# Software pipelining across batch trips: first head pair's scores, next-x transposes and values/gate projections moved to other points, with the bank and semaphore bookkeeping that follows

A Trainium2 kernel in raw Bass, reviewed for correctness before it was run.

## The reference

~~~python
import numpy as np
import jax
import jax.numpy as jnp
def _softmax(x, axis=-1):
    return jax.nn.softmax(x, axis=axis)
def _gelu(x):
    return jax.nn.gelu(x, approximate=True)
def _silu(x):
    return jax.nn.silu(x)
def _sigmoid(x):
    return jax.nn.sigmoid(x)
def _layernorm(x, axis=-1, eps=1e-05):
    m = jnp.mean(x, axis=axis, keepdims=True)
    v = jnp.var(x, axis=axis, keepdims=True)
    return (x - m) / jnp.sqrt(v + eps)
def _scatter_add(tgt, idx, src, axis=0):
    return tgt.at[idx].add(src)
def _segment_sum(src, seg, n):
    return jax.ops.segment_sum(src, seg, n)
kernel_name = 'mk_decoder_postln_d1_seqx_r4_112c3c'
def setup_inputs(seed: int=0):
    np.random.seed(seed)
    _w = jnp.asarray
    def _rec_inputs():
        import jax
        import jax.numpy as jnp
        _rk = jax.random.key(seed)
        x = 7.22e-05 + 1 * jax.random.normal(jax.random.fold_in(_rk, 1), (8, 512, 256), jnp.float32)
        _lenS = 512 - jax.random.randint(jax.random.fold_in(_rk, 7), (8,), 0, max(1, 512 // 4) + 1, jnp.int32)
        _lenS2 = 512 - jax.random.randint(jax.random.fold_in(_rk, 8), (8,), 0, max(1, 512 // 4) + 1, jnp.int32)
        _ctx_1024P = jax.random.normal(jax.random.fold_in(_rk, 11), (8, 16, 256), jnp.float32)
        _ctx_1024c = jax.random.dirichlet(jax.random.fold_in(_rk, 511), 0.3 * jnp.ones((16,), jnp.float32), (8, 512))
        _ctx_1024t = jnp.einsum('bsk,bkd->bsd', _ctx_1024c, _ctx_1024P)
        _ctx_1024t = _ctx_1024t * jax.lax.rsqrt(jnp.mean(jnp.square(_ctx_1024t)) + 1e-12) * 0.953939
        ctx_1024 = 4.13588e-05 + 0.999923 * (_ctx_1024t + 0.3 * jax.random.normal(jax.random.fold_in(_rk, 611), (8, 512, 256), jnp.float32))
        return (x, ctx_1024)
    x, ctx_1024 = _rec_inputs()
    def _L0_attn_setup():
        import jax, jax.numpy as jnp
        import numpy as np
        B, T, DIM = (2, 256, 256)
        H, D = (16, 64)
        key = jax.random.key(seed)
        k1, k2, k3, k4 = jax.random.split(key, 4)
        s = DIM ** (-0.5)
        return {'x': jax.random.normal(k1, (B, T, DIM), jnp.float32), 'w_qkv': jax.random.normal(k2, (DIM, 3 * H * D), jnp.float32) * s, 'w_gate': jax.random.normal(k3, (DIM, H * D), jnp.float32) * s, 'w_out': jax.random.normal(k4, (H * D, DIM), jnp.float32) * s}
    _L0_attn_all = _L0_attn_setup()
    _L0_attn_in = {k: v for k, v in _L0_attn_all.items() if k in ('w_qkv', 'w_gate', 'w_out')}
    del _L0_attn_all
    def _L0_xattn_setup():
        import jax, jax.numpy as jnp
        import numpy as np
        D_MODEL = 256
        NUM_HEADS = 16
        key = jax.random.key(seed)
        ks = jax.random.split(key, 11)
        B, T, D = (4, 512, D_MODEL)
        scale = 1.0 / np.sqrt(D)
        inp = {'q': jax.random.normal(ks[0], (B, T, D), jnp.float32), 'k': jax.random.normal(ks[1], (B, T, D), jnp.float32), 'v': jax.random.normal(ks[2], (B, T, D), jnp.float32), 'W_q': jax.random.normal(ks[3], (D, D), jnp.float32) * scale, 'b_q': jnp.zeros((D,), jnp.float32), 'W_k': jax.random.normal(ks[4], (D, D), jnp.float32) * scale, 'b_k': jnp.zeros((D,), jnp.float32), 'W_v': jax.random.normal(ks[5], (D, D), jnp.float32) * scale, 'b_v': jnp.zeros((D,), jnp.float32), 'W_o': jax.random.normal(ks[6], (D, D), jnp.float32) * scale, 'b_o': jnp.zeros((D,), jnp.float32)}
        return inp
    _L0_xattn_all = _L0_xattn_setup()
    _L0_xattn_in = {k: v for k, v in _L0_xattn_all.items() if k in ('W_q', 'b_q', 'W_k', 'b_k', 'W_v', 'b_v', 'W_o', 'b_o')}
    del _L0_xattn_all
    def _L0_ffn_setup():
        import jax, jax.numpy as jnp
        import numpy as np
        B, N, D = (4, 512, 256)
        SPARSITY = 0.01
        key = jax.random.key(seed)
        k1, k2, k3 = jax.random.split(key, 3)
        x = jax.random.normal(k1, (B, N, D), dtype=jnp.float32)
        spatial = jax.random.normal(k2, (D, D), dtype=jnp.float32) * 0.02
        freq = jnp.fft.fft(spatial, axis=-1)
        k = int(D * SPARSITY)
        mag = jnp.abs(freq)
        kth = jax.lax.top_k(mag, k)[0][:, -1:]
        w_sparse = jnp.where(mag >= kth, freq, 0.0 + 0j)
        bias = jax.random.normal(k3, (D,), dtype=jnp.float32) * 0.01
        return {'x': x, 'w_freq_real': jnp.real(w_sparse).astype(jnp.float32), 'w_freq_imag': jnp.imag(w_sparse).astype(jnp.float32), 'bias': bias}
    _L0_ffn_all = _L0_ffn_setup()
    _L0_ffn_in = {k: v for k, v in _L0_ffn_all.items() if k in ('w_freq_real', 'w_freq_imag', 'bias')}
    del _L0_ffn_all
    return {'x': x, 'ctx_1024': ctx_1024, 'L0_attn_w_qkv': _L0_attn_in['w_qkv'], 'L0_attn_w_gate': _L0_attn_in['w_gate'], 'L0_attn_w_out': _L0_attn_in['w_out'], 'L0_xattn_W_q': _L0_xattn_in['W_q'], 'L0_xattn_b_q': _L0_xattn_in['b_q'], 'L0_xattn_W_k': _L0_xattn_in['W_k'], 'L0_xattn_b_k': _L0_xattn_in['b_k'], 'L0_xattn_W_v': _L0_xattn_in['W_v'], 'L0_xattn_b_v': _L0_xattn_in['b_v'], 'L0_xattn_W_o': _L0_xattn_in['W_o'], 'L0_xattn_b_o': _L0_xattn_in['b_o'], 'L0_ffn_w_freq_real': _L0_ffn_in['w_freq_real'], 'L0_ffn_w_freq_imag': _L0_ffn_in['w_freq_imag'], 'L0_ffn_bias': _L0_ffn_in['bias']}
def reference(x, ctx_1024, L0_attn_w_qkv, L0_attn_w_gate, L0_attn_w_out, L0_xattn_W_q, L0_xattn_b_q, L0_xattn_W_k, L0_xattn_b_k, L0_xattn_W_v, L0_xattn_b_v, L0_xattn_W_o, L0_xattn_b_o, L0_ffn_w_freq_real, L0_ffn_w_freq_imag, L0_ffn_bias):
    import jax
    import jax.numpy as jnp
    def _L0_attn_ref(x, w_qkv, w_gate, w_out):
        import jax, jax.numpy as jnp
        import numpy as np
        B, T, DIM = (2, 256, 256)
        H, D = (16, 64)
        b, t, c = x.shape
        qkv = (x @ w_qkv).reshape(b, t, 3, H, D)
        q, k, v = (qkv[:, :, 0], qkv[:, :, 1], qkv[:, :, 2])
        gate = jax.nn.sigmoid((x @ w_gate).reshape(b, t, H, D))
        q = jax.nn.elu(q) + 1.0
        k = jax.nn.elu(k) + 1.0
        k_cum = jnp.cumsum(k, axis=1)
        kv = jnp.cumsum(k[..., None, :] * v[..., :, None], axis=1)
        numerator = jnp.einsum('bthj,bthij->bthi', q, kv)
        denominator = jnp.einsum('bthj,bthj->bth', q, k_cum)
        out = numerator / (denominator[..., None] + 1e-06)
        out = out * gate
        return out.reshape(b, t, H * D) @ w_out
    def _L0_xattn_ref(q, k, v, W_q, b_q, W_k, b_k, W_v, b_v, W_o, b_o):
        import jax, jax.numpy as jnp
        import numpy as np
        D_MODEL = 256
        NUM_HEADS = 16
        B, T, D = q.shape
        H = NUM_HEADS
        hd = D // H
        def split_heads(x):
            return x.reshape(B, T, H, hd).transpose(0, 2, 1, 3)
        qh = split_heads(q @ W_q + b_q)
        kh = split_heads(k @ W_k + b_k)
        vh = split_heads(v @ W_v + b_v)
        score = jnp.einsum('bhqd,bhkd->bhqk', qh, kh) / jnp.sqrt(jnp.float32(hd))
        attn = jax.nn.softmax(score, axis=-1)
        out = jnp.einsum('bhqk,bhkd->bhqd', attn, vh)
        out = out.transpose(0, 2, 1, 3).reshape(B, T, D)
        return out @ W_o + b_o
    def _L0_ffn_ref(x, w_freq_real, w_freq_imag, bias):
        import jax, jax.numpy as jnp
        import numpy as np
        B, N, D = (4, 512, 256)
        SPARSITY = 0.01
        w = jax.lax.complex(w_freq_real, w_freq_imag)
        x_freq = jnp.fft.fft(x, axis=-1)
        y_freq = jnp.einsum('bnd,do->bno', x_freq, w)
        y = jnp.real(jnp.fft.ifft(y_freq, axis=-1))
        return y + bias
    x = _layernorm(x + _L0_attn_ref(x, L0_attn_w_qkv, L0_attn_w_gate, L0_attn_w_out), axis=-1)
    x = _layernorm(x + _L0_xattn_ref(x, ctx_1024, ctx_1024, L0_xattn_W_q, L0_xattn_b_q, L0_xattn_W_k, L0_xattn_b_k, L0_xattn_W_v, L0_xattn_b_v, L0_xattn_W_o, L0_xattn_b_o), axis=-1)
    x = _layernorm(x + _L0_ffn_ref(x, L0_ffn_w_freq_real, L0_ffn_w_freq_imag, L0_ffn_bias), axis=-1)
    return x
_drawn_inputs = setup_inputs
def setup_inputs(seed=0):
    import zlib
    import numpy as np
    out = dict(_drawn_inputs(seed))
    spreads = {'L0_xattn_b_q': (0.0, 0.44),
     'L0_xattn_b_k': (0.0, 0.8),
     'L0_xattn_b_v': (0.0, 0.1),
     'L0_xattn_b_o': (0.0, 0.1)}
    factors = {'L0_ffn_bias': 6.943}
    for name, (base, spread) in spreads.items():
        noise = np.random.default_rng([zlib.crc32(name.encode()), seed]).standard_normal(out[name].shape)
        drawn = base * np.exp(spread * noise) if base else spread * noise
        out[name] = jnp.asarray(drawn.astype(out[name].dtype))
    for name, factor in factors.items():
        out[name] = (out[name] * factor).astype(out[name].dtype)
    return out
~~~

## The kernel before

This version passed the check below.

Parts that the change does not touch are left out, as marked.

~~~python
from contextlib import ExitStack
import concourse.bass as bass
from concourse import mybir
ALU = mybir.AluOpType
ACT = mybir.ActivationFunctionType
F32 = mybir.dt.float32
F32R = mybir.dt.float32r
BF16 = mybir.dt.bfloat16
I32 = mybir.dt.int32
X = mybir.AxisListType.X
P = 128
EPS_LN = 1e-5
EPS_DEN = 1e-6
RSQRT_SEED = 0x5F3759DF
TERMS = [(0, 0), (0, 1), (0, 2), (1, 0), (1, 1), (2, 0)]
def decoder_kernel(nc, x, ctx, w_qkv, w_gate, w_out, W_q, b_q, W_k, b_k, W_v, b_v, W_o, b_o,
                   w_re, w_im, f_bias, consts, dft, out):
    B, T, C = x.shape
    H = 16
    D = w_gate.shape[1] // H
    HD = C // H
    NT = T // P
    NC = C // P
    PAIRS = H // 2
    V1 = D + 1
    QUERY_SCALE = float(HD) ** -0.5
    assert (T, C, D, HD) == (512, 256, 64, 16)
    with ExitStack() as stack:
        def sb(name, shape, dt=F32):
            return stack.enter_context(nc.sbuf_tensor(name, shape, dt))
        def sem(name):
            return stack.enter_context(nc.semaphore(name))
# ... lines 33 to 60 left out
        ARENA = 34 * 256
# ... lines 62 to 95 left out
        staged_parts = nc.dram_tensor("staged_parts", [2, H, len(TERMS), HD, T], BF16).ap()
        T0, T1, PJ0, PJ1, S0, S1, OA, OB = BANKS = ["T0", "T1", "PJ0", "PJ1", "S0", "S1", "OA", "OB"]
        ps = {b: stack.enter_context(nc.psum_tensor("ps_" + b, [P, 512], F32)) for b in BANKS}
        TB, PJ, SB, OBANK, FOUR = [T0, T1], [PJ0, PJ1], [S0, S1], [OA, OB], [T0, T1, PJ0, PJ1]
        full_act = {b: sem("full_act_" + b) for b in BANKS}
        full_dve = {b: sem("full_dve_" + b) for b in [PJ0, PJ1, S0, S1, OA, OB]}
        handed = {b: sem("handed_" + b) for b in FOUR}
        evacuated = {b: sem("evacuated_" + b) for b in BANKS}
        elu_halves = sem("elu_halves")
        state_ready = sem("state_ready")
        og_ready = sem("og_ready")
        x1_ready = sem("x1_ready")
        x2_ready = sem("x2_ready")
# ... lines 109 to 154 left out
        w_spec = xw[:].rearrange("p (s k) c -> p s k c", s=2)
        table = v2[:].rearrange("p a b c -> p (a b c)")[:, 0:3 * NC * C].rearrange("p (s k c) -> p s k c", s=3, k=NC)
        specT = raw[2][:, 0:NT * C].rearrange("p (s k c) -> p s k c", s=2, k=NC)
        STEPS = [(g, kt) for g in range(4) for kt in range(NT)]
        AHEAD = 28
        TURN_STEPS = {4 * g + 5: g for g in range(3)}
        VALUES_AFTER = {-2: (0, 0), -1: (0, 1), 5: (0, 2), 10: (0, 3), 16: (1, 0), 21: (1, 1)}
        KEY_RING = [T0, T1, PJ0]
        QUERY_RING = [S0, S1, PJ1]
        TAIL = 10
        MAXIMA_AFTER = {16 * g + 18: g for g in range(3)}
        LAST_MAXIMA = ((64 - AHEAD) // 4, 1)
        def query_bank(i):
# ... lines 168 to 176 left out
        def _(sp):
# ... lines 178 to 187 left out
            sp.dma_start(ident_mask[:], consts).then_inc(ident_landed, 16)
            sp.dma_start(land[:], x[0].rearrange("(t p) c -> p t c", p=P)).then_inc(x_landed, 16)
            for n, loads in enumerate(sources):
                if n >= 4:
# ... lines 192 to 195 left out
                if n == 3:
# ... lines 197 to 201 left out
                    for dst, src in ((bq_col, b_q), (bk_col, b_k)):
                        sp.dma_start(dst[:], src.rearrange("(m p) -> p m", p=P),
                                     allow_slow_non_contiguous=True).then_inc(consts_landed, 16)
            with sp.Fori(0, B) as b:
                sp.wait_ge(x_consumed, 1)
                sp.sem_inc(x_consumed, -1)
                sp.dma_start(land[:], ctx[bass.ds(b, 1)].rearrange("o (t p) c -> p (o t) c", p=P)).then_inc(ctx_landed, 16)
                sp.wait_ge(ctx_consumed, 1)
                sp.sem_inc(ctx_consumed, -1)
                sp.dma_start(land[:], x[bass.ds((b + 1) % B, 1)].rearrange("o (t p) c -> p (o t) c", p=P)).then_inc(x_landed, 16)
                def stage(side, m, part):
                    sp.wait_ge(parts_made[side][part], m + 1)
# ... lines 214 to 301 left out
        def _(pe):
            uses = dict.fromkeys(BANKS, 0)
            def take_back(*others):
                for s, n in others:
                    pe.wait_ge(s, n)
                    pe.sem_inc(s, -n)
                for bank in BANKS:
                    if uses[bank]:
                        pe.wait_ge(evacuated[bank], uses[bank] + (bank in PJ))
                        pe.sem_inc(evacuated[bank], -uses[bank])
                for bank in BANKS:
                    uses[bank] = 0
            def claim(bank):
                uses[bank] += 1
                pe.wait_ge(evacuated[bank], uses[bank])
            def evacuated_last(*banks):
                for bank in banks:
                    pe.wait_ge(evacuated[bank], uses[bank] + 1)
            def three(out, lhs, rhs, start, stop):
                for n, (i, j) in enumerate(((0, 0), (0, 1), (1, 0))):
                    last = pe.matmul(out, lhs[i], rhs[j], start=start and n == 0, stop=stop and n == 2,
                                     skip_group_check=True)
                return last
            def turn(src, bank, c):
                claim(bank)
                for t in range(NT):
                    last = pe.transpose(ps[bank][:, t * P:(t + 1) * P], src[:, t, c * P:(c + 1) * P], ident)
                last.then_inc(full_act[bank], 1)
            def turn_normalised(ready):
                claim(T0)
                claim(T1)
                for t in range(NT):
                    if t % 2 == 0:
                        pe.wait_ge(ready, t // 2 + 1)
                    for c in range(NC):
                        last = pe.transpose(ps[TB[c]][:, t * P:(t + 1) * P], xw[:, t, c * P:(c + 1) * P], ident)
                        if t == NT - 1:
                            last.then_inc(full_act[TB[c]], 1)
                pe.sem_inc(ready, -2)
            def project(banks, w, cols, a, parts_in=()):
                for bank in banks:
                    claim(bank)
                for c in range(NC):
                    evacuated_last(*parts_in[c:c + 1])
                    for bank, f in zip(banks, cols):
                        last = three(ps[bank][:], [w[0][:, c, f], w[1][:, c, f]], [a[0][:, c, :], a[1][:, c, :]],
                                     c == 0, c == NC - 1)
                        if c == NC - 1:
                            last.then_inc(full_act[bank], 1)
            def token_major(banks, a, w, halves=(0, 1), parts_in=()):
                for bank in banks:
                    claim(bank)
                for c in range(2):
                    evacuated_last(*parts_in[c:c + 1])
                    for bank, u in zip(banks, halves):
# ... lines 357 to 361 left out
                        if c == 1:
                            last.then_inc(full_dve[bank], 1)
            ta, tb = (ta_hi, ta_lo), (tb_hi, tb_lo)
            wqk = (wqk_hi, wqk_lo)
            qk_use = {}
            def project_qk(p, side):
                at_col = side * H * D + p * P
                project([PJ[side]], wqk, [slice(at_col, at_col + P)], ta)
                qk_use[p, side] = uses[PJ[side]]
            def values_gate(g, t, banks=PJ):
                bank = banks[t % 2]
                claim(bank)
                for c in range(NC):
                    last = three(ps[bank][:], [ta_hi[:, c, t * P:(t + 1) * P], ta_lo[:, c, t * P:(t + 1) * P]],
                                 [wvg_hi[:, c, g, :], wvg_lo[:, c, g, :]], c == 0, c == NC - 1)
                last.then_inc(full_act[bank], 1)
            def next_x():
                pe.wait_ge(x_landed, 16)
                pe.sem_inc(x_landed, -16)
                for c in range(NC):
                    turn(land, TB[c], c)
            def next_qk():
                for side in range(2):
                    project_qk(0, side)
            def next_values():
                for t in (2, 3):
                    values_gate(1, t, TB)
            for bank in BANKS:
                pe.sem_inc(evacuated[bank], 1)
            pe.wait_ge(ident_landed, 16)
            next_x()
            evacuated_last(T0, T1)
            pe.wait_ge(w_lo_done, 2)
            next_values()
            for g, t in VALUES_AFTER.values():
                values_gate(g, t, TB)
            pe.wait_ge(four_landed, 48)
            COS, SIN, NCOS = range(3)
            for s, (a, b) in enumerate(((COS, SIN), (SIN, NCOS))):
                for f in range(NC):
                    for e in range(NC):
                        for part, tab in enumerate((a, b)):
                            last = pe.matmul(ps[OBANK[s]][:, f * C:(f + 1) * C], w_spec[:, part, e, f * P:(f + 1) * P],
                                             table[:, tab, e, :], start=(f == e == part == 0),
                                             stop=(e == part == 1), skip_group_check=True)
                last.then_inc(spec_full, 1)
            pe.wait_ge(spec_copied, 2)
            for d in range(NC):
                for s, tab in enumerate((COS, SIN)):
                    for f in range(NC):
                        last = pe.matmul(ps[S0][:, d * C:(d + 1) * C], specT[:, s, f, d * P:(d + 1) * P],
                                         table[:, tab, f, :], start=(d == s == f == 0), stop=(s == f == 1),
                                         skip_group_check=True)
            last.then_inc(mix_full, 1)
            pe.wait_ge(w_lo_done, 7)
            pe.wait_ge(filled, 5)
            next_qk()
            take_back()
            with pe.Fori(0, B) as _b:
                def out_project(g, banks):
                    token_major(banks, tb, (wout_hi[:, 2 * g:2 * g + 2], wout_lo[:, 2 * g:2 * g + 2]))
                def turn_og(p):
                    pe.wait_ge(og_ready, p + 1)
                    claim(T1)
                    for t in range(NT):
                        last = pe.transpose(ps[T1][:, t * P:(t + 1) * P], og[:, t, :], ident)
                    last.then_inc(full_act[T1], 1)
                def attend(p, c, bank, at0):
                    o = ps[bank][:, at0:at0 + 2 * V1]
# ... lines 431 to 434 left out
                    for h in range(2):
                        last = pe.matmul(o[:, h * V1:(h + 1) * V1], sT[:, h, ch],
                                         v1[:, (p // 2) % 2, c, 2 * (p % 2) + h, :],
                                         start=(c == 0 and h == 0), stop=True, skip_group_check=True)
                    return last
                def keys_two(m):
                    project([PJ[m]], (wx_hi[:, 1], wx_lo[:, 1]), [slice(m * P, (m + 1) * P)], ta)
                def values_two(u):
                    token_major([PJ[u]], ta, (wx_hi[:, 2], wx_lo[:, 2]), [u])
                for p in range(PAIRS):
                    if p > 0:
                        for side in range(2):
                            pe.wait_ge(evacuated[PJ[side]], qk_use[p, side] + 1)
                    claim(S0)
                    claim(S1)
                    for c in range(NT):
                        ch = slice(c * P, (c + 1) * P)
                        for h in range(2):
                            hd = slice(h * D, (h + 1) * D)
                            last = pe.matmul(ps[SB[h]][:, ch], k1[hd, p % 2, ch], q1[hd, p % 2, ch],
                                             start=True, stop=True)
                            if c == NT - 1:
                                last.then_inc(full_dve[SB[h]], 1)
                    claim(T0)
                    for c in range(NT - 1):
                        last = pe.transpose(ps[T0][:, c * P:(c + 1) * P], k1[:, p % 2, c * P:(c + 1) * P], ident)
                    last.then_inc(full_act[T0], 1)
                    last_pair = p == PAIRS - 1
                    if not last_pair:
                        project_qk(p + 1, 0)
                    else:
                        pe.wait_ge(ctx_landed, 16)
                        pe.sem_inc(ctx_landed, -16)
                        for c in range(NC):
                            turn(land, PJ[c], c)
                    claim(OB)
                    evacuated_last(T0)
                    for c in range(NT - 1):
                        for h in range(2):
                            last = pe.matmul(ps[OB][h * D:(h + 1) * D, c * V1:(c + 1) * V1], ktok[:, c, h * D:(h + 1) * D],
                                             v1[:, (p // 2) % 2, c, 2 * (p % 2) + h, :],
                                             start=(c == 0), stop=True, skip_group_check=True)
                    last.then_inc(full_dve[OB], 1)
                    if not last_pair:
                        project_qk(p + 1, 1)
# ... lines 480 to 490 left out
                    pe.wait_ge(state_ready, p + 1)
                    attend(p, 1, OA, 2 * V1).then_inc(full_dve[OA], 1)
                    if 2 <= g_next < 4:
                        values_gate(g_next, 2 * (p % 2) + 1)
                    attend(p, 2, OB, 3 * V1)
                    attend(p, 3, OB, 5 * V1).then_inc(full_dve[OB], 1)
                    if p >= 2 and p % 2 == 0:
                        evacuated_last(T1)
                        out_project(p // 2 - 1, PJ)
                        if p == 2:
                            evacuated_last(PJ0, PJ1)
                            pe.sem_inc(x_consumed, 1)
                values_two(0)
                turn_og(PAIRS - 1)
                values_two(1)
                evacuated_last(T1)
                out_project(3, SB)
                for m in range(2):
                    keys_two(m)
                turn_normalised(x1_ready)
                project(PJ, (wx_hi[:, 0], wx_lo[:, 0]), [slice(0, P), slice(P, C)], tb, TB)
                pe.sem_inc(residual_free, 1)
                next_x()
                def scores_by_query(i):
                    h, t = divmod(i, NT)
                    if i % 16 == 0:
                        pe.wait_ge(stacked[i // 16], 32)
                        pe.sem_inc(stacked[i // 16], -32)
                    bank = query_bank(i)
                    claim(bank)
                    pe.matmul(ps[bank][:], qs[0:96, h, t * P:(t + 1) * P], ks[0:96, h, :],
                              start=True, stop=True).then_inc(full_dve[bank], 1)
                def max_rows(g):
                    bank = max_bank(g)
                    claim(bank)
                    for t in range(NT):
                        last = pe.transpose(ps[bank][0:4, t * P:(t + 1) * P], rowmax[:, g, t, :], ident)
                    last.then_inc(full_act[bank], 1)
                def query_unit(i):
                    scores_by_query(i)
# ... lines 531 to 533 left out
                def scores_by_key(n, j):
# ... lines 535 to 538 left out
                    pe.matmul(ps[bank][:], ks[0:98, 4 * g + j, kt * P:(kt + 1) * P], qs[0:98, 4 * g + j, :],
                              start=True, stop=True).then_inc(full_act[bank], 1)
                def weigh(n):
                    g, kt = STEPS[n]
                    bank, use = probs_use[n]
                    pe.wait_ge(evacuated[bank], use + 1)
                    bank = OBANK[g % 2]
                    if kt == 0:
                        claim(bank)
                    for j in range(4):
                        last = pe.matmul(ps[bank][32 * j:32 * j + 32, :], v2[:, kt, 4 * g + j, :],
                                         probs[:, kt % 2, j, :], start=(kt == 0), stop=(kt == NT - 1),
                                         skip_group_check=True)
                    if kt == NT - 1:
                        last.then_inc(full_dve[bank], 1)
                def turn_back(g):
                    bank = OBANK[g % 2]
                    evacuated_last(bank)
                    claim(bank)
                    for t in range(NT):
                        last = pe.transpose(ps[bank][:, t * P:(t + 1) * P], oT[:, t * P:(t + 1) * P], ident)
                    last.then_inc(full_dve[bank], 1)
                evacuated_last(T0, T1)
                for i in range(-2, AHEAD):
                    if i >= 0:
                        query_unit(i)
                    if i in VALUES_AFTER:
                        values_gate(*VALUES_AFTER[i], TB)
                for n, (g, kt) in enumerate(STEPS):
                    if kt == 0:
                        pe.wait_ge(mrow_landed, 32 * (g + 1))
                    for j in range(4):
                        scores_by_key(n, j)
                        if AHEAD + 4 * n + j < 64:
                            query_unit(AHEAD + 4 * n + j)
                        if (n, j) == LAST_MAXIMA:
# ... lines 575 to 584 left out
                project_qk(0, 1)
                evacuated_last(OB)
                for c in range(NC):
                    turn(att_out, TB[c], c)
                token_major(SB, tb, (wx_hi[:, 3], wx_lo[:, 3]), parts_in=TB)
                next_values()
                turn_normalised(x2_ready)
                token_major(OBANK, tb, (mix_hi, mix_lo), parts_in=TB)
                pe.sem_inc(residual_free, 1)
                take_back((state_ready, PAIRS), (og_ready, PAIRS))
        @block.scalar
        def _(act):
            seen = dict.fromkeys(full_act, 0)
            def take_back():
                for bank in full_act:
                    if seen[bank]:
                        act.sem_inc(full_act[bank], -seen[bank])
                    seen[bank] = 0
            def full(bank):
                seen[bank] += 1
                act.wait_ge(full_act[bank], seen[bank])
            def high(bank, hi):
                full(bank)
                act.activation(hi, ps[bank][:], ACT.Copy).then_inc(handed[bank], 1)
            def elu(side):
                full(PJ[side])
                act.activation(e_part[:, side, :], ps[PJ[side]][:], ACT.Exp)
                act.activation(r_part[:, side, :], ps[PJ[side]][:], ACT.Relu).then_inc(elu_halves, 1)
            def values_gate(g, t, banks=PJ):
                bank = banks[t % 2]
                full(bank)
                act.activation(v1[:, g % 2, t, :, 0:D], ps[bank][:, 0:256].rearrange("p (h d) -> p h d", h=4), ACT.Copy)
                act.activation(gates[g % 2][:, t, :], ps[bank][:, 256:512], ACT.Tanh, scale=0.5).then_inc(evacuated[bank], 1)
            def next_x():
                for c in range(NC):
                    high(TB[c], ta_hi[:, c, :])
            def next_qk():
                for side in range(2):
                    elu(side)
            def next_values():
                for t in (2, 3):
                    values_gate(1, t, TB)
            def first_of_three(side, m):
                full(PJ[m])
                bias = (bk_col, bqs_col)[side][:, m:m + 1]
                scale = (1.0, QUERY_SCALE)[side]
                act.activation(parts[side][m][:, 0, :], ps[PJ[m]][:], ACT.Identity, bias=bias, scale=scale).then_inc(parts_made[side][0], 1)
                act.activation(rests[side][m], ps[PJ[m]][:], ACT.Identity, bias=bias, scale=scale).then_inc(first_part[side], 1)
                act.drain().then_inc(evacuated[PJ[m]], 1)
            def max_rows(g):
                full(max_bank(g))
                act.activation(mrow[:, 0, :], ps[max_bank(g)][0:4, :], ACT.Copy, scale=-1.0).then_inc(mrow_first, 1)
            def split(n):
                act.wait_ge(raw_landed[n], 64 if n == 5 else 16)
                act.activation(pieces[n][0], raw_view(n), ACT.Copy).then_inc(w_hi_done, 1)
            next_x()
            split(0)
            split(1)
            act.wait_ge(filled, 1)
            split(2)
            next_values()
            split(3)
            for g, t in list(VALUES_AFTER.values())[:3]:
                values_gate(g, t, TB)
            split(4)
            for g, t in list(VALUES_AFTER.values())[3:]:
                values_gate(g, t, TB)
            split(5)
            act.wait_ge(w_lo_done, 3)
            for s in range(2):
                act.wait_ge(spec_full, s + 1)
                act.activation(specT[:, s].rearrange("p k c -> p (k c)"), ps[OBANK[s]][:], ACT.Copy).then_inc(spec_copied, 1)
            act.wait_ge(mix_full, 1)
            act.activation(mix_hi[:].rearrange("p k c -> p (k c)"), ps[S0][:], ACT.Copy, scale=1.0 / C).then_inc(mix_hi_done, 1)
            act.wait_ge(consts_landed, 80)
            act.activation(bqs_col[:], bq_col[:], ACT.Copy, scale=QUERY_SCALE)
            act.wait_ge(filled, 5)
            next_qk()
            take_back()
            with act.Fori(0, B) as _b:
                for p in range(PAIRS):
                    full(T0)
                    act.activation(ktok.rearrange("p c j -> p (c j)"), ps[T0][:, 0:3 * P], ACT.Copy).then_inc(evacuated[T0], 1)
                    if p + 1 < PAIRS:
                        elu(0)
                        elu(1)
                    else:
                        for c in range(NC):
                            high(PJ[c], ta_hi[:, c, :])
                    if p >= 1:
                        high(T1, tb_hi[:, (p - 1) % 2, :])
                    if 2 <= p // 2 + 1 < 4:
                        for i in range(2):
                            values_gate(p // 2 + 1, 2 * (p % 2) + i)
                high(T1, tb_hi[:, 1, :])
                for m in range(2):
                    first_of_three(0, m)
                for c in range(NC):
                    high(TB[c], tb_hi[:, c, :])
                for m in range(2):
                    first_of_three(1, m)
                next_x()
                for i in range(-2, AHEAD):
                    if i in MAXIMA_AFTER:
                        max_rows(MAXIMA_AFTER[i])
                    if i in VALUES_AFTER:
                        values_gate(*VALUES_AFTER[i], TB)
                for n in range(16):
                    for j in range(4):
                        bank = key_bank(n, j)
                        full(bank)
                        act.activation(probs[:, n % 2, j, :], ps[bank][:], ACT.Exp).then_inc(evacuated[bank], 1)
                        i = AHEAD + 4 * n + j
                        if i in MAXIMA_AFTER:
                            max_rows(MAXIMA_AFTER[i])
                        if (n, j) == LAST_MAXIMA:
                            max_rows(3)
                next_qk()
                for c in range(NC):
                    high(TB[c], tb_hi[:, c, :])
                next_values()
                for c in range(NC):
                    high(TB[c], tb_hi[:, c, :])
                take_back()
        @block.vector
        def _(dve):
            seen = dict.fromkeys([*full_dve, *(("handed", b) for b in handed), "elu", "mrow"], 0)
            own = [0]
            def take_back():
                for s, n in [(full_dve[b], seen[b]) for b in full_dve] + [(handed[b], seen["handed", b]) for b in handed] + [
                        (elu_halves, seen["elu"]), (mrow_first, seen["mrow"]),
                        (dve_done, own[0])]:
# ... lines 717 to 721 left out
            def after(ins):
                own[0] += 1
                ins.then_inc(dve_done, 1)
                dve.wait_ge(dve_done, own[0])
            def full(bank):
                seen[bank] += 1
                dve.wait_ge(full_dve[bank], seen[bank])
            def low(bank, hi, lo):
                seen["handed", bank] += 1
                dve.wait_ge(handed[bank], seen["handed", bank])
                dve.tensor_tensor(lo, ps[bank][:], hi.bitcast(F32), ALU.subtract).then_inc(evacuated[bank], 1)
            def elu(dst, side):
                seen["elu"] += 1
                dve.wait_ge(elu_halves, seen["elu"])
                dve.scalar_tensor_tensor(dst, e_part[:, side, :], 1.0, r_part[:, side, :], ALU.min, ALU.add
                                         ).then_inc(evacuated[PJ[side]], 1)
            def next_x():
                for c in range(NC):
                    low(TB[c], ta_hi[:, c, :], ta_lo[:, c, :])
            def next_qk():
                elu(q1[:, 0, :], 0)
                elu(k1[:, 0, :], 1)
            next_x()
            for n, (hi, lo) in enumerate(pieces):
                dve.wait_ge(w_hi_done, n + 1)
                dve.tensor_tensor(lo, raw_view(n), hi.bitcast(F32), ALU.subtract).then_inc(w_lo_done, 1)
            dve.wait_ge(mix_hi_done, 1)
            dve.scalar_tensor_tensor(mix_lo[:].rearrange("p k c -> p (k c)"), ps[S0][:], 1.0 / C,
                                     mix_hi[:].rearrange("p k c -> p (k c)").bitcast(F32), ALU.mult, ALU.subtract
                                     ).then_inc(w_lo_done, 1)
            dve.sem_inc(stored, 16)
            dve.wait_ge(consts_landed, 80)
            dve.wait_ge(filled, 5)
            next_qk()
            take_back()
            with dve.Fori(0, B) as _b:
                def gated(p, half, bank, at0):
                    full(bank)
                    o = ps[bank][:, at0:at0 + 4 * V1].rearrange("p (n v) -> p n v", n=4)
                    after(dve.tensor_scalar(den[:], o[:, :, D], 2.0, 2.0 * EPS_DEN, ALU.mult, ALU.add))
                    after(dve.reciprocal(rden[:], den[:]))
                    dst = og[:, 2 * half:2 * half + 2, :]
                    after(dve.tensor_tensor(dst.rearrange("p c (h d) -> p (c h) d", h=2), o[:, :, 0:D],
                                            rden[:].unsqueeze(2).to_broadcast([P, 4, D]), ALU.mult))
                    gt = gates[(p // 2) % 2][:, 2 * half:2 * half + 2, (p % 2) * P:(p % 2 + 1) * P]
                    return dve.scalar_tensor_tensor(dst, gt, 1.0, dst, ALU.add, ALU.mult)
                def add_projected(u, bank, base):
                    full(bank)
                    return dve.tensor_tensor(xw[:, 2 * u:2 * u + 2, :], ps[bank][:].rearrange("p (t c) -> p t c", t=2),
                                             base[:, 2 * u:2 * u + 2, :], ALU.add)
                def add_and_measure(banks, stats):
                    for u in range(2):
                        after(add_projected(u, banks[u], xw))
# ... lines 775 to 780 left out
                    return ins
                def layer_norm(banks, ready):
                    after(add_and_measure(banks, mv))
                    after(rsqrt_seed(dve, after, rs_v[:], rs_y[:], mv[:, :, 1]))
                    newton(dve, after, rs_v[:], rs_t[:], rs_y[:], fused=True)
                    for t in range(NT):
                        ins = dve.tensor_scalar(xw[:, t, :], xw[:, t, :], mv[:, t, 0:1], rs_y[:, t:t + 1],
                                                ALU.subtract, ALU.mult)
                        if t % 2 == 1:
                            ins.then_inc(ready, 1)
                for p in range(PAIRS):
                    for h in range(2):
                        full(SB[h])
                        dve.tensor_tensor(sT[:, h, :].rearrange("p (c t) -> p c t", c=NT),
                                          ps[SB[h]][:].rearrange("p (c t) -> p c t", c=NT),
                                          causal.unsqueeze(1).to_broadcast([P, NT, P]), ALU.mult
                                          ).then_inc(evacuated[SB[h]], 1)
                    full(OB)
                    for c in range(NT - 1):
                        for h in range(2):
                            hd = slice(h * D, (h + 1) * D)
                            src = ps[OB][hd, c * V1:(c + 1) * V1]
                            if c == 0:
                                ins = dve.tensor_copy(state[hd, c, h, :], src)
                            else:
                                ins = dve.tensor_tensor(state[hd, c, h, :], src, state[hd, c - 1, h, :], ALU.add)
                        if c < NT - 2:
                            after(ins)
# ... lines 809 to 815 left out
                    if p >= 1:
                        low(T1, tb_hi[:, (p - 1) % 2, :], tb_lo[:, (p - 1) % 2, :])
                    gated(p, 0, OA, 0).then_inc(evacuated[OA], 1)
                    gated(p, 1, OB, 3 * V1).then_inc(og_ready, 1)
                    dve.drain().then_inc(evacuated[OB], 1)
                    if p >= 2 and p % 2 == 0:
                        if p == 2:
                            dve.wait_ge(stored, 16)
                            dve.sem_inc(stored, -16)
                        for u in range(2):
                            add_projected(u, PJ[u], land if p == 2 else xw).then_inc(evacuated[PJ[u]], 1)
                low(T1, tb_hi[:, 1, :], tb_lo[:, 1, :])
                for u in range(2):
                    full(PJ[u])
                    for i in range(2):
                        ins = dve.tensor_tensor(v2[:, 2 * u + i, :, 0:HD],
                                                ps[PJ[u]][:, i * C:(i + 1) * C].rearrange("p (h d) -> p h d", h=H),
                                                bv_rows[:].rearrange("p (h d) -> p h d", h=H), ALU.add)
                    ins.then_inc(evacuated[PJ[u]], 1)
                layer_norm(SB, x1_ready)
                for c in range(NC):
                    low(TB[c], tb_hi[:, c, :], tb_lo[:, c, :])
                for m in range(2):
                    parts_two_three(dve, after, 1, m)
                next_x()
                def row_max(i):
                    h, t = divmod(i, NT)
                    bank = query_bank(i)
                    dst = rowmax[:, h // 4, t, h % 4:h % 4 + 1]
                    full(bank)
                    dve.tensor_reduce(dst, ps[bank][:], X, ALU.max).then_inc(evacuated[bank], 1)
                def max_rows(g):
                    seen["mrow"] += 1
                    dve.wait_ge(mrow_first, seen["mrow"])
                    dve.scalar_tensor_tensor(mrow[:, 1, :], ps[max_bank(g)][0:4, :], -1.0, mrow[:, 0, :],
                                             ALU.mult, ALU.subtract).then_inc(mrow_ready, 1)
                    dve.drain().then_inc(evacuated[max_bank(g)], 1)
                def keep_sums(g):
                    bank = OBANK[g % 2]
                    full(bank)
                    dve.tensor_copy(oT, ps[bank][:]).then_inc(evacuated[bank], 1)
                def normalise(g):
                    bank = OBANK[g % 2]
# ... lines 859 to 862 left out
                    dve.tensor_tensor(dst, o[:, :, :, 0:HD], rsum[:].unsqueeze(3).to_broadcast([P, NT, 4, HD]), ALU.mult
                                      ).then_inc(evacuated[bank], 1)
                def query_unit(i):
                    row_max(i)
# ... lines 867 to 878 left out
                    if n + 1 in TURN_STEPS:
                        keep_sums(TURN_STEPS[n + 1])
                keep_sums(3)
                normalise(3)
                for c in range(NC):
                    low(TB[c], tb_hi[:, c, :], tb_lo[:, c, :])
                dve.wait_ge(biased, 1)
                layer_norm(SB, x2_ready)
                next_qk()
                for c in range(NC):
                    low(TB[c], tb_hi[:, c, :], tb_lo[:, c, :])
                dve.wait_ge(biased, 2)
                dve.sem_inc(biased, -2)
                add_and_measure(OBANK, last_mv).then_inc(last_stats, 1)
                take_back()
            dve.wait_ge(stored, 16)
_INS = ['x', 'ctx_1024', 'L0_attn_w_qkv', 'L0_attn_w_gate', 'L0_attn_w_out', 'L0_xattn_W_q', 'L0_xattn_b_q',
        'L0_xattn_W_k', 'L0_xattn_b_k', 'L0_xattn_W_v', 'L0_xattn_b_v', 'L0_xattn_W_o', 'L0_xattn_b_o',
        'L0_ffn_w_freq_real', 'L0_ffn_w_freq_imag', 'L0_ffn_bias']
def kernel(**inputs):
# ... lines 899 to 903 left out
    def give(name, a):
        a = np.ascontiguousarray(a)
        arrays[name] = a
        args.append(nc.dram_tensor(name, a.shape, mybir.dt.from_np(a.dtype), kind="ExternalInput").ap())
# ... lines 908 to 914 left out
    args.append(nc.dram_tensor("out", shape, F32, kind="ExternalOutput").ap())
# ... lines 916 to 919 left out
~~~

## The change

The change fills idle engine time at the joints of the batch loop. Head pair 0's score matmuls, key transposes, causal mask and `ktok` copy for the next batch now run in the tail of the current trip (and once in the preamble), through the shared helpers `pair_scores`, `mask` and `keys_by_token`. The next batch's x is transposed into OA/OB right after the context keys are projected, instead of into T0/T1 after the query projection. Four values/gate projections then cover the wait for the staged query and key parts, and `take_back` no longer needs its extra wait on PJ.

~~~diff
--- before.py
+++ after.py
@@ -98,9 +98,9 @@
         ps = {b: stack.enter_context(nc.psum_tensor("ps_" + b, [P, 512], F32)) for b in BANKS}
         TB, PJ, SB, OBANK, FOUR = [T0, T1], [PJ0, PJ1], [S0, S1], [OA, OB], [T0, T1, PJ0, PJ1]
         full_act = {b: sem("full_act_" + b) for b in BANKS}
         full_dve = {b: sem("full_dve_" + b) for b in [PJ0, PJ1, S0, S1, OA, OB]}
-        handed = {b: sem("handed_" + b) for b in FOUR}
+        handed = {b: sem("handed_" + b) for b in [*FOUR, OA, OB]}
         evacuated = {b: sem("evacuated_" + b) for b in BANKS}
         elu_halves = sem("elu_halves")
         state_ready = sem("state_ready")
         og_ready = sem("og_ready")
@@ -157,9 +157,9 @@
         specT = raw[2][:, 0:NT * C].rearrange("p (s k c) -> p s k c", s=2, k=NC)
         STEPS = [(g, kt) for g in range(4) for kt in range(NT)]
         AHEAD = 28
         TURN_STEPS = {4 * g + 5: g for g in range(3)}
-        VALUES_AFTER = {-2: (0, 0), -1: (0, 1), 5: (0, 2), 10: (0, 3), 16: (1, 0), 21: (1, 1)}
+        VALUES_AFTER = {-4: (0, 0), -3: (0, 1), -2: (0, 2), -1: (0, 3), 20: (1, 0), 24: (1, 1)}
         KEY_RING = [T0, T1, PJ0]
         QUERY_RING = [S0, S1, PJ1]
         TAIL = 10
         MAXIMA_AFTER = {16 * g + 18: g for g in range(3)}
@@ -306,9 +306,9 @@
                     pe.wait_ge(s, n)
                     pe.sem_inc(s, -n)
                 for bank in BANKS:
                     if uses[bank]:
-                        pe.wait_ge(evacuated[bank], uses[bank] + (bank in PJ))
+                        pe.wait_ge(evacuated[bank], uses[bank])
                         pe.sem_inc(evacuated[bank], -uses[bank])
                 for bank in BANKS:
                     uses[bank] = 0
             def claim(bank):
@@ -374,13 +374,28 @@
                 for c in range(NC):
                     last = three(ps[bank][:], [ta_hi[:, c, t * P:(t + 1) * P], ta_lo[:, c, t * P:(t + 1) * P]],
                                  [wvg_hi[:, c, g, :], wvg_lo[:, c, g, :]], c == 0, c == NC - 1)
                 last.then_inc(full_act[bank], 1)
-            def next_x():
+            def pair_scores(p):
+                claim(S0)
+                claim(S1)
+                for c in range(NT):
+                    ch = slice(c * P, (c + 1) * P)
+                    for h in range(2):
+                        hd = slice(h * D, (h + 1) * D)
+                        last = pe.matmul(ps[SB[h]][:, ch], k1[hd, p % 2, ch], q1[hd, p % 2, ch],
+                                         start=True, stop=True)
+                        if c == NT - 1:
+                            last.then_inc(full_dve[SB[h]], 1)
+                claim(T0)
+                for c in range(NT - 1):
+                    last = pe.transpose(ps[T0][:, c * P:(c + 1) * P], k1[:, p % 2, c * P:(c + 1) * P], ident)
+                last.then_inc(full_act[T0], 1)
+            def next_x(banks):
                 pe.wait_ge(x_landed, 16)
                 pe.sem_inc(x_landed, -16)
                 for c in range(NC):
-                    turn(land, TB[c], c)
+                    turn(land, banks[c], c)
             def next_qk():
                 for side in range(2):
                     project_qk(0, side)
             def next_values():
@@ -388,10 +403,10 @@
                     values_gate(1, t, TB)
             for bank in BANKS:
                 pe.sem_inc(evacuated[bank], 1)
             pe.wait_ge(ident_landed, 16)
-            next_x()
-            evacuated_last(T0, T1)
+            next_x(PJ)
+            evacuated_last(*PJ)
             pe.wait_ge(w_lo_done, 2)
             next_values()
             for g, t in VALUES_AFTER.values():
                 values_gate(g, t, TB)
@@ -415,8 +430,10 @@
             last.then_inc(mix_full, 1)
             pe.wait_ge(w_lo_done, 7)
             pe.wait_ge(filled, 5)
             next_qk()
+            evacuated_last(*PJ)
+            pair_scores(0)
             take_back()
             with pe.Fori(0, B) as _b:
                 def out_project(g, banks):
                     token_major(banks, tb, (wout_hi[:, 2 * g:2 * g + 2], wout_lo[:, 2 * g:2 * g + 2]))
@@ -444,22 +461,9 @@
                 for p in range(PAIRS):
                     if p > 0:
                         for side in range(2):
                             pe.wait_ge(evacuated[PJ[side]], qk_use[p, side] + 1)
-                    claim(S0)
-                    claim(S1)
-                    for c in range(NT):
-                        ch = slice(c * P, (c + 1) * P)
-                        for h in range(2):
-                            hd = slice(h * D, (h + 1) * D)
-                            last = pe.matmul(ps[SB[h]][:, ch], k1[hd, p % 2, ch], q1[hd, p % 2, ch],
-                                             start=True, stop=True)
-                            if c == NT - 1:
-                                last.then_inc(full_dve[SB[h]], 1)
-                    claim(T0)
-                    for c in range(NT - 1):
-                        last = pe.transpose(ps[T0][:, c * P:(c + 1) * P], k1[:, p % 2, c * P:(c + 1) * P], ident)
-                    last.then_inc(full_act[T0], 1)
+                        pair_scores(p)
                     last_pair = p == PAIRS - 1
                     if not last_pair:
                         project_qk(p + 1, 0)
                     else:
@@ -506,12 +510,12 @@
                 evacuated_last(T1)
                 out_project(3, SB)
                 for m in range(2):
                     keys_two(m)
+                next_x(OBANK)
                 turn_normalised(x1_ready)
                 project(PJ, (wx_hi[:, 0], wx_lo[:, 0]), [slice(0, P), slice(P, C)], tb, TB)
                 pe.sem_inc(residual_free, 1)
-                next_x()
                 def scores_by_query(i):
                     h, t = divmod(i, NT)
                     if i % 16 == 0:
                         pe.wait_ge(stacked[i // 16], 32)
@@ -557,10 +561,10 @@
                     claim(bank)
                     for t in range(NT):
                         last = pe.transpose(ps[bank][:, t * P:(t + 1) * P], oT[:, t * P:(t + 1) * P], ident)
                     last.then_inc(full_dve[bank], 1)
-                evacuated_last(T0, T1)
-                for i in range(-2, AHEAD):
+                evacuated_last(*OBANK)
+                for i in range(-4, AHEAD):
                     if i >= 0:
                         query_unit(i)
                     if i in VALUES_AFTER:
                         values_gate(*VALUES_AFTER[i], TB)
@@ -587,8 +591,10 @@
                 for c in range(NC):
                     turn(att_out, TB[c], c)
                 token_major(SB, tb, (wx_hi[:, 3], wx_lo[:, 3]), parts_in=TB)
                 next_values()
+                evacuated_last(*PJ)
+                pair_scores(0)
                 turn_normalised(x2_ready)
                 token_major(OBANK, tb, (mix_hi, mix_lo), parts_in=TB)
                 pe.sem_inc(residual_free, 1)
                 take_back((state_ready, PAIRS), (og_ready, PAIRS))
@@ -614,11 +620,14 @@
                 bank = banks[t % 2]
                 full(bank)
                 act.activation(v1[:, g % 2, t, :, 0:D], ps[bank][:, 0:256].rearrange("p (h d) -> p h d", h=4), ACT.Copy)
                 act.activation(gates[g % 2][:, t, :], ps[bank][:, 256:512], ACT.Tanh, scale=0.5).then_inc(evacuated[bank], 1)
-            def next_x():
-                for c in range(NC):
-                    high(TB[c], ta_hi[:, c, :])
+            def next_x(banks):
+                for c in range(NC):
+                    high(banks[c], ta_hi[:, c, :])
+            def keys_by_token():
+                full(T0)
+                act.activation(ktok.rearrange("p c j -> p (c j)"), ps[T0][:, 0:3 * P], ACT.Copy).then_inc(evacuated[T0], 1)
             def next_qk():
                 for side in range(2):
                     elu(side)
             def next_values():
@@ -636,9 +645,9 @@
                 act.activation(mrow[:, 0, :], ps[max_bank(g)][0:4, :], ACT.Copy, scale=-1.0).then_inc(mrow_first, 1)
             def split(n):
                 act.wait_ge(raw_landed[n], 64 if n == 5 else 16)
                 act.activation(pieces[n][0], raw_view(n), ACT.Copy).then_inc(w_hi_done, 1)
-            next_x()
+            next_x(PJ)
             split(0)
             split(1)
             act.wait_ge(filled, 1)
             split(2)
@@ -659,13 +668,14 @@
             act.wait_ge(consts_landed, 80)
             act.activation(bqs_col[:], bq_col[:], ACT.Copy, scale=QUERY_SCALE)
             act.wait_ge(filled, 5)
             next_qk()
+            keys_by_token()
             take_back()
             with act.Fori(0, B) as _b:
                 for p in range(PAIRS):
-                    full(T0)
-                    act.activation(ktok.rearrange("p c j -> p (c j)"), ps[T0][:, 0:3 * P], ACT.Copy).then_inc(evacuated[T0], 1)
+                    if p > 0:
+                        keys_by_token()
                     if p + 1 < PAIRS:
                         elu(0)
                         elu(1)
                     else:
@@ -678,14 +688,14 @@
                             values_gate(p // 2 + 1, 2 * (p % 2) + i)
                 high(T1, tb_hi[:, 1, :])
                 for m in range(2):
                     first_of_three(0, m)
+                next_x(OBANK)
                 for c in range(NC):
                     high(TB[c], tb_hi[:, c, :])
                 for m in range(2):
                     first_of_three(1, m)
-                next_x()
-                for i in range(-2, AHEAD):
+                for i in range(-4, AHEAD):
                     if i in MAXIMA_AFTER:
                         max_rows(MAXIMA_AFTER[i])
                     if i in VALUES_AFTER:
                         values_gate(*VALUES_AFTER[i], TB)
@@ -702,8 +712,9 @@
                 next_qk()
                 for c in range(NC):
                     high(TB[c], tb_hi[:, c, :])
                 next_values()
+                keys_by_token()
                 for c in range(NC):
                     high(TB[c], tb_hi[:, c, :])
                 take_back()
         @block.vector
@@ -734,15 +745,22 @@
                 seen["elu"] += 1
                 dve.wait_ge(elu_halves, seen["elu"])
                 dve.scalar_tensor_tensor(dst, e_part[:, side, :], 1.0, r_part[:, side, :], ALU.min, ALU.add
                                          ).then_inc(evacuated[PJ[side]], 1)
-            def next_x():
-                for c in range(NC):
-                    low(TB[c], ta_hi[:, c, :], ta_lo[:, c, :])
+            def next_x(banks):
+                for c in range(NC):
+                    low(banks[c], ta_hi[:, c, :], ta_lo[:, c, :])
+            def mask():
+                for h in range(2):
+                    full(SB[h])
+                    dve.tensor_tensor(sT[:, h, :].rearrange("p (c t) -> p c t", c=NT),
+                                      ps[SB[h]][:].rearrange("p (c t) -> p c t", c=NT),
+                                      causal.unsqueeze(1).to_broadcast([P, NT, P]), ALU.mult
+                                      ).then_inc(evacuated[SB[h]], 1)
             def next_qk():
                 elu(q1[:, 0, :], 0)
                 elu(k1[:, 0, :], 1)
-            next_x()
+            next_x(PJ)
             for n, (hi, lo) in enumerate(pieces):
                 dve.wait_ge(w_hi_done, n + 1)
                 dve.tensor_tensor(lo, raw_view(n), hi.bitcast(F32), ALU.subtract).then_inc(w_lo_done, 1)
             dve.wait_ge(mix_hi_done, 1)
@@ -752,8 +770,9 @@
             dve.sem_inc(stored, 16)
             dve.wait_ge(consts_landed, 80)
             dve.wait_ge(filled, 5)
             next_qk()
+            mask()
             take_back()
             with dve.Fori(0, B) as _b:
                 def gated(p, half, bank, at0):
                     full(bank)
@@ -788,14 +807,10 @@
                                                 ALU.subtract, ALU.mult)
                         if t % 2 == 1:
                             ins.then_inc(ready, 1)
                 for p in range(PAIRS):
-                    for h in range(2):
-                        full(SB[h])
-                        dve.tensor_tensor(sT[:, h, :].rearrange("p (c t) -> p c t", c=NT),
-                                          ps[SB[h]][:].rearrange("p (c t) -> p c t", c=NT),
-                                          causal.unsqueeze(1).to_broadcast([P, NT, P]), ALU.mult
-                                          ).then_inc(evacuated[SB[h]], 1)
+                    if p > 0:
+                        mask()
                     full(OB)
                     for c in range(NT - 1):
                         for h in range(2):
                             hd = slice(h * D, (h + 1) * D)
@@ -834,11 +849,11 @@
                     ins.then_inc(evacuated[PJ[u]], 1)
                 layer_norm(SB, x1_ready)
                 for c in range(NC):
                     low(TB[c], tb_hi[:, c, :], tb_lo[:, c, :])
+                next_x(OBANK)
                 for m in range(2):
                     parts_two_three(dve, after, 1, m)
-                next_x()
                 def row_max(i):
                     h, t = divmod(i, NT)
                     bank = query_bank(i)
                     dst = rowmax[:, h // 4, t, h % 4:h % 4 + 1]
@@ -881,13 +896,14 @@
                 keep_sums(3)
                 normalise(3)
                 for c in range(NC):
                     low(TB[c], tb_hi[:, c, :], tb_lo[:, c, :])
+                next_qk()
                 dve.wait_ge(biased, 1)
                 layer_norm(SB, x2_ready)
-                next_qk()
                 for c in range(NC):
                     low(TB[c], tb_hi[:, c, :], tb_lo[:, c, :])
+                mask()
                 dve.wait_ge(biased, 2)
                 dve.sem_inc(biased, -2)
                 add_and_measure(OBANK, last_mv).then_inc(last_stats, 1)
                 take_back()
~~~

## The check

The check is the build for the chip, then a run in the instruction-level simulator with its race detector on. The run must end, and the outputs must be finite and agree with the reference within bounds. The ways it can end:

A. it passes
B. a data race: two accesses to the same memory (SBUF, PSUM or DRAM) that nothing orders, a PSUM bank conflict among them
C. a semaphore race: a wait that different increments can meet, or an increment or clear that is not ordered with a wait and can change what the wait sees
D. deadlock or hang: instructions wait on each other for ever, whether the build finds the cycle, the simulator stops, or the run times out
E. NaN or inf turns up in an output or on the way
F. wrong values: finite, but they differ from the reference by more than the check allows
G. a read of memory that was never written or still holds another tile's data, or an access out of bounds
H. the build refuses the kernel: no space, an operand or instruction that the hardware rules do not allow, or a check of the builder such as low-precision accumulation
I. the chip stops the program with an error

## The review, before the run

**Bank order in the trip tail.** PE fills T0 for att_out, value t=2, the `pair_scores(0)` transposes, then `turn_normalised`. ACT drains it as `high`, `next_values`, `keys_by_token`, `high`, in the same order. S0/S1 carry the output projection and then the scores. DVE takes them in `layer_norm(SB, x2_ready)` and then in `mask()`. `claim(S0)` holds the scores until the projection has been evacuated.

**Tail cycle check.**
- PE at `evacuated_last(*PJ)` needs both elus. DVE now runs `next_qk()` before `layer_norm`, needing only ACT's `elu_halves` and att_out's `handed`, both issued earlier.
- `claim(S0)` needs `layer_norm`, which needs `biased` 1, released mid-trip.
- DVE's `low` for x2 needs `turn_normalised`, which follows `pair_scores` on PE. `mask()` comes after it and blocks nothing that PE needs sooner.
- No cycle.

**Counts across the loop edge.** Each semaphore `evacuated[b]` starts at 1 and ends a trip at uses+1.
- `take_back` waits for uses and subtracts uses, so S0/S1 hold 0 until `mask` lands, then 1.
- In the preamble S0 has uses 1: 1-1=0, then 1 after the mask.
- T0 has 4 value uses plus the key transpose, so 5. `evacuated_last(T0)` at p=0 has uses 0 and waits for 1, which is exactly the `ktok` copy.
- OA/OB already left a trip with their last evacuation pending, so this pattern is not new.
- Dropping `(bank in PJ)` is covered by `evacuated_last(*PJ)` before each `pair_scores(0)`.
- `qk_use` is read only for p > 0, inside the same trip.

**q1, k1, sT, ktok.** Slot 0 of q1/k1 is written before `pair_scores(0)` reads it. sT and `ktok` were last read at pair 7. `mask(1)` follows `gated(0, …)` on DVE, and the `ktok` write for p=1 waits for a transpose issued after p=0's state matmuls.

**x moved to OBANK.** `full_act` covers every bank. `handed` now includes OA and OB, and DVE's `seen` and `take_back` iterate over `handed`. ACT overwrites `ta_hi` only after `first_of_three(0, m)` has seen both key projections, and `low` follows `handed`; the later query projection reads tb. `claim(OA)`/`claim(OB)` wait for `gated(7)`. `evacuated_last(*OBANK)` orders both halves of ta before `values_gate`. The earlier `x_landed` wait depends on a DMA that SP issues after `ctx_consumed`, before its staging waits.

**VALUES_AFTER.** PE and ACT both use `range(-4, AHEAD)`. The value order is unchanged, so the preamble slices `[:3]` and `[3:]` still match. Banks alternate T0, T1, T0, T1, and entries 20 and 24 still precede the first key at 28. v1 and gates slot 0 were last read at pair 5. The maxima at 18 come before the value at 20 on both engines.

**Preamble.** S0 held the mix product outside the `claim` count. PE waits `w_lo_done` 7, the DVE read, which itself follows `mix_hi_done`. PJ takes x first, and `next_qk` then claims its second use.

**PSUM written bits.** Score matmuls keep `start=True`, and no accumulation group is open in OA/OB when the x transposes land. The Trainium skill's PSUM page says two engines in one bank and quadrant collide even on reads; ACT's `high` and DVE's `low` on OA are serialised by `handed`.

**Numerics and limits.** The same products are formed in the same precision. Two more semaphores are a small addition.

**Least trusted place.** The layout of the views `ktok`, `rests` and `oT`, and the wait before `attend(p, 0, …)`, are in omitted lines. If `rests[1]` shared bytes with `ta_lo`, the earlier `next_x` on DVE would be overwritten by `first_of_three(1, m)`. A hard-coded S-bank count at p=0 would hang. The moved `ktok` and sT writes come after all attention reads, so sharing with attention buffers would be harmless, and the visible code uses `evacuated_last` throughout.

Chances: A 0.78, B 0.07, C 0.03, D 0.05, E 0.005, F 0.03, G 0.01, H 0.02, I 0.005.

Forecast: A

## The result

The version passed the check.

## Why

No earlier try and no run with a part left out is shown. The pass shows that the kernel holds under this check; the reasons below come from the code.

**Pair 0 scores and q1/k1.** The old trip end waited for `uses[bank] + (bank in PJ)`, so both ELU results were ready when the next trip began its scores. That extra wait is gone. `evacuated_last(*PJ)` now stands directly before each `pair_scores(0)`, in the preamble and in the tail. Nothing claims PJ again before `take_back`, so PJ keeps its baseline of 1. In the preamble each PJ bank has two uses, one from `next_x(PJ)` and one from `next_qk()`. The wait is therefore for 3, and subtracting 2 leaves 1. Dropping the new wait in the preamble would let PE read q1 and k1 while DVE writes them, because the in-loop `qk_use` wait runs only for `p > 0`.

**Bank counts over the loop edge.** `take_back` asks for all evacuations but the last.
- After the preamble's single S0 use the count is 1 − 1 = 0, and `mask()` brings it to 1.
- T0 has four value uses and one key transpose in the preamble. Its count goes to 0 and reaches 1 when `keys_by_token()` lands.
- At p = 0, `evacuated_last(T0)` has no uses yet and waits for 1, which on entry from the preamble is exactly that copy.
- At the back edge T0's last use is the x2 turn. Its `claim(T0)` has already waited for the copy, and `token_major(OBANK, …, parts_in=TB)` for the x2 evacuation, so T0 is back at 1 after `take_back`.

The fills are matched on the reading side as well. `mask()` and `keys_by_token()` run before their engines' `take_back()`, and inside the loop both are skipped at p = 0. Keeping one of them at p = 0 would add a wait with no fill of its own.

**Order of the readers in the tail.** PE fills T0 for att_out, a value tile, the key transposes and x2. ACT reads in that order. PE fills S0/S1 with the output projection and then the scores; DVE runs `layer_norm(SB, x2_ready)` and then `mask()`. With `mask()` first, it would take the projection for scores.

`next_qk()` stays ahead of the x2 `low` calls. Behind them it would hang: PE reaches `evacuated_last(*PJ)` before `turn_normalised(x2_ready)`. DVE would wait for that turn, and PE for the ELU.

**x in OA/OB.** `handed` gains both banks, and DVE's `seen` and `take_back` are built from `handed`. `claim` waits for pair 7's `gated` evacuations. PE issues the transposes after both `keys_two` calls, and ACT sees those projections in `first_of_three(0, m)` before it overwrites `ta_hi`. `low` follows `handed`, and `evacuated_last(*OBANK)` precedes the value projections. The query projection reads `tb`, so the new ta does not disturb it.

ACT hands over OA/OB before TB, while DVE takes TB first. The handoffs have separate semaphores, and ACT's TB work waits for no DVE evacuation of OA/OB, so the difference closes no cycle.

**Values and maxima.** PE and ACT both changed to `range(-4, AHEAD)`. With the old start on either side, entries −4 and −3 would be skipped there and T0/T1 fills would no longer match.

**Not settled by the text.** The waits before `attend(p, 0, …)`, the producers of `biased` and `ctx_consumed`, and the storage behind `ktok`, `rests` and `oT` are in omitted lines. The pass shows no reported conflict there but not the mechanism. Any speed gain is not run.

## On a chip

The pass leaves open a run on a chip: its timing, and the overlap of ACT, DVE and PE on OA/OB, are not run. The skill's PSUM page says that two engines in one bank and quadrant at once raise an error, reads included; by the code, `full_act`, `handed` and `evacuated` serialise the x handoff in OA/OB.

## The review in hindsight

The forecast was right. The deciding step was the count across the loop edge: "T0 has 4 value uses plus the key transpose, so 5", followed by the observation that `evacuated_last(T0)` at p = 0 waits for exactly the `ktok` copy. That holds on entry from the preamble; at the back edge it is the `claim(T0)` in `turn_normalised(x2_ready)` that waits for the copy, which the review did not say. With it went the finding that `evacuated_last(*PJ)` replaces the removed `(bank in PJ)`. Those two bear on counts and waits that the change alters directly.

The tail cycle check was also sound, since it followed both engines through `next_qk()`, `layer_norm`, `low` and `mask()`.

Two steps rest on less than they say. "the visible code uses `evacuated_last` throughout" is too broad: `weigh` waits on a saved `use + 1`, and the pair loop on `qk_use[p, side] + 1`. So the form of the omitted wait before `attend(p, 0, …)` was inferred rather than shown. Likewise "`biased` 1, released mid-trip" is not shown: the code that raises `biased`, and any link from the first `residual_free` increment to it, is left out. Neither changed the forecast.

## What to carry to other kernels

When work moves from the head of a loop trip to the tail of the one before, recompute each semaphore from its baseline at both entries to the loop, the preamble and the back edge. Find which wait at the old place also ordered operands, and check that one stands before the new place. Then list, for each bank, the fills of the producer beside the reads of every consumer, and check that each helper skipped at the first inner step has been run exactly once before it.
